# A change to a kernel

A Trainium2 kernel in raw Bass. Each change is traced through the code before it is run; then its result is given, and at the end why.

## The inputs

From the reference program:

~~~python
kernel_name = 'mk_adj_preln_d2_adj_r2_39f15f'
~~~

The reference program's inputs, by name, type and shape:

~~~text
x: float32 [32, 256, 512]
adj: float32 [256, 256]
L0_gnn_wq: float32 [256]
L0_gnn_wk: float32 [256]
L0_gnn_bm: float32 [256]
L1_gnn_W_lang: float32 [512, 512]
L1_gnn_W_grav: float32 [512, 512]
L1_gnn_W_V: float32 [512, 512]
L1_gnn_W_O: float32 [512, 512]
L1_gnn_gate_logit: float32 []
L1_gnn_log_sigma: float32 []
~~~

## The kernel

This version passes the check below. Parts that the changes do not touch are left out, as marked.

~~~python
import concourse.bass as bass
from concourse import mybir
from contextlib import ExitStack
def adjacency_two_layer_kernel(nc: bass.Bass, x, adj, adj_ext, bm, w_lang_t, w_grav_t, w_v, w_o_t,
                               gate_logit, log_sigma, out):
    fp32, fp32r = mybir.dt.float32, mybir.dt.float32r
    ALU = mybir.AluOpType
    ACT = mybir.ActivationFunctionType
    AX = mybir.AxisListType
    B, C, N = x.shape
    PAIRS = B // 2
    CB, NB = C // 128, N // 128
    LN_EPS, TINY = 1e-5, 1e-8
    SLOPE = 0.01
    CE = C + 2
    with ExitStack() as ctx:
        def sb(name, shape, dt=fp32):
            return ctx.enter_context(nc.sbuf_tensor(name, shape, dt))
        def sem(name):
            return ctx.enter_context(nc.semaphore(name))
        wl_hi, wl_lo = sb("wl_hi", [128, NB, N], fp32r), sb("wl_lo", [128, NB, N], fp32r)
        wg_hi, wg_lo = sb("wg_hi", [128, NB, N], fp32r), sb("wg_lo", [128, NB, N], fp32r)
        wov_hi, wov_lo = sb("wov_hi", [128, NB, N], fp32r), sb("wov_lo", [128, NB, N], fp32r)
        ae_hi, ae_lo = sb("ae_hi", [128, CB, CE], fp32r), sb("ae_lo", [128, CB, CE], fp32r)
        adjz = sb("adjz", [128, CB, C])
        bm_rows = sb("bm_rows", [128, C])
        ident = sb("ident", [128, 128])
# ... lines 28 to 32 left out
        h_hi, h_lo = sb("h_hi", [128, CB, N], fp32r), sb("h_lo", [128, CB, N], fp32r)
        hab = sb("hab", [128, 2, C])
        ha_hi, ha_lo = sb("ha_hi", [128, NB, C], fp32r), sb("ha_lo", [128, NB, C], fp32r)
        v_row = sb("v_row", [128, N])
        p_f = sb("p_f", [128, NB, N])
        p_hi, p_lo = sb("p_hi", [128, NB, N], fp32r), sb("p_lo", [128, NB, N], fp32r)
        p_sum = sb("p_sum", [128, N])
        rz_row = sb("rz_row", [128, N])
        x1 = sb("x1", [128, 2, CB, N])
        keep = sb("keep", [128, 2, CB, N])
        h2 = sb("h2", [128, 2, CB, N])
        ht_hi, ht_lo = sb("ht_hi", [128, NB, 2 * C], fp32r), sb("ht_lo", [128, NB, 2 * C], fp32r)
# ... lines 45 to 49 left out
        k_f = sb("k_f", [128, 2, CB, C])
# ... lines 51 to 57 left out
        qk = sb("qk", [128, 2, NB, 2])
# ... lines 59 to 62 left out
        col_a, col_b, col_v = sb("col_a", [128, 2, NB]), sb("col_b", [128, 2, NB]), sb("col_v", [128, 2, NB])
# ... lines 64 to 73 left out
        coef = sb("coef", [128, 2, 2, CB])
        bank = [ctx.enter_context(nc.psum_tensor(f"bank{j}", [128, 512], fp32)) for j in range(8)]
        ae_f = h2[:, 0, :, 0:CE]
        L0_BANK, SUM_BANK, L1_BANK = bank[0:2], bank[2:4], bank[4:8]
        HT_BANK = [L1_BANK[j] for j in (0, 1, 2, 3)]
        ZL_BANK = [L1_BANK[j] for j in (0, 1, 0, 1)]
        KT_BANK = [L1_BANK[j] for j in (2, 3)]
        V_BANK = [L1_BANK[j] for j in (2, 3, 0, 3)]
        GL_BANK = [L1_BANK[j] for j in (1, 2)]
        ZG_BANK = [L1_BANK[j] for j in (3, 0, 1, 2)]
        GG_BANK = [L1_BANK[j] for j in (0, 1)]
        ROW_BANK = [L1_BANK[j] for j in (2, 3)]
# ... lines 86 to 100 left out
        s_hhi = sem("s_hhi")
        s_hlo = sem("s_hlo")
        s_ha = sem("s_ha")
        s_hab = sem("s_hab")
        s_qk = sem("s_qk")
        s_hahi, s_halo = sem("s_hahi"), sem("s_halo")
# ... lines 107 to 112 left out
        s_vrow = sem("s_vrow")
        s_pf = sem("s_pf")
        s_phi, s_plo = sem("s_phi"), sem("s_plo")
        s_part = sem("s_part")
        s_num = sem("s_num")
        s_tt = sem("s_tt")
        s_zsum = sem("s_zsum")
        s_zinv = sem("s_zinv")
        s_rzt = sem("s_rzt")
        s_rz = sem("s_rz")
        s_y = sem("s_y")
        s_x1 = sem("s_x1")
        s_h2 = sem("s_h2")
        s_keep = sem("s_keep")
        s_ht = sem("s_ht")
        s_hthi, s_htlo = sem("s_hthi"), sem("s_htlo")
        s_zl, s_zg = sem("s_zl"), sem("s_zg")
        s_zhi, s_zlo = sem("s_zhi"), sem("s_zlo")
        s_v = sem("s_v")
        s_vhi, s_vlo = sem("s_vhi"), sem("s_vlo")
        s_gl, s_gg = sem("s_gl"), sem("s_gg")
        s_glc, s_ggc = sem("s_glc"), sem("s_ggc")
# ... lines 135 to 138 left out
        s_rows = sem("s_rows")
# ... lines 140 to 145 left out
        s_coef = sem("s_coef")
        s_ks = sem("s_ks")
# ... lines 148 to 153 left out
        def run(eng, step):
            step(-1, False, False, True, True)
            step(0, False, True, True, True)
            with eng.Fori(1, PAIRS - 2) as i:
                step(i, True, True, True, True)
            step(PAIRS - 2, True, True, True, False)
            step(PAIRS - 1, True, True, False, False)
            step(PAIRS, True, False, False, False)
# ... lines 162 to 165 left out
            def load(p, b):
                sp.dma_start(x_in[:, b], x_v[bass.ds(2 * p + b, 1)].rearrange("b p t n -> p (b t) n")
                             ).then_inc(s_xin[b], 16)
            def store(i, b):
                sp.wait_ge(s_out, 4 * i + 2 * b + 2)
                sp.dma_start(out_v[bass.ds(2 * i + b, 1)].rearrange("b p t n -> p (b t) n"), keep[:, b]
                             ).then_inc(s_stored[b], 16)
# ... lines 173 to 187 left out
            def step(i, late, l1, l0, ahead):
                p = i + 1
                for b in range(2):
                    if late:
                        store(i - 1, b)
                    if ahead:
                        sp.wait_ge(s_x1, 2 * p + b + 1)
                        load(p + 1, b)
# ... lines 196 to 209 left out
            def norm_scale(layer, p, b):
                n = 2 * p + b + 1
                j = 2 * layer + b
                pool.wait_ge(s_var[layer], n)
                pool.tensor_tensor(rstd[:, j], var[:, j], minus_half[:], ALU.pow).then_inc(s_rstd[layer], 1)
                pool.wait_ge(s_rstd[layer], n)
                pool.tensor_tensor(nmr[:, j], nmean[:, j], rstd[:, j], ALU.mult).then_inc(s_nmr[layer], 1)
            def h_low(p, b):
                pool.wait_ge(s_hhi, 2 * p + b + 1)
                pool.wait_ge(s_ha, 8 * p + 4 * b)
                pool.tensor_tensor(h_lo[:], h[:], h_hi[:].bitcast(fp32), ALU.subtract).then_inc(s_hlo, 1)
# ... lines 221 to 229 left out
            def mask_scaled(i, b):
                pool.wait_ge(s_rows, 2 * i + b + 1)
                for t in range(CB):
                    last = pool.tensor_tensor(k_f[:, b, t], adjz[:, t], rows[:, b, 0], ALU.mult)
                last.then_inc(s_mrn, 1)
            def inverse_norm(i, b):
                pool.wait_ge(s_sqlm, 2 * i + b + 1)
                pool.tensor_tensor(r_norm[:, b], sq_lm[:, b], minus_half[:], ALU.pow).then_inc(s_rn, 1)
            def step(i, late, l1, l0, ahead):
                p = i + 1
                if late:
                    mask_scaled(i - 1, 0)
                    mask_scaled(i - 1, 1)
                if l0:
                    p_total(p, 0)
                    norm_scale(0, p, 1)
                    h_low(p, 1)
                    norm_scale(1, p, 0)
                if l1:
                    inverse_norm(i, 0)
                    inverse_norm(i, 1)
                if l0:
                    p_total(p, 1)
                if ahead:
                    norm_scale(0, p + 1, 0)
                    h_low(p + 1, 0)
                if l0:
                    norm_scale(1, p, 1)
# ... lines 258 to 261 left out
        def _(act):
            def copy(o, i):
                return act.activation(o, i, ACT.Copy)
# ... lines 265 to 268 left out
            def h_make(p, b):
                n = 2 * p + b
                act.wait_ge(s_xin[b], 16 * p + 16)
                act.wait_ge(s_nmr[0], n + 1)
                act.wait_ge(s_hlo, n)
                for t in range(CB):
                    last = act.activation(h[:, t], x_in[:, b, t], ACT.Relu, scale=rstd[:, b, t:t + 1],
                                          bias=nmr[:, b, t:t + 1])
                last.then_inc(s_h, 1)
                act.wait_ge(s_h, n + 1)
                act.wait_ge(s_ha, 8 * p + 4 * b)
                copy(h_hi[:], h[:]).then_inc(s_hhi, 1)
            def ha_high(p, b, blocks=range(NB)):
                act.wait_ge(s_num, 4 * p + 2 * b)
                for j in blocks:
                    act.wait_ge(s_hab, 8 * p + 4 * b + j + 1)
                    copy(ha_hi[:, j], hab[:, j % 2]).then_inc(s_hahi, 1)
            def columns(p, b):
                act.wait_ge(s_arg, 2 * p + b + 1)
                act.activation(col_v[:, b], k_pos[:, b], ACT.Exp, scale=SLOPE - 1.0)
                act.activation(col_a[:, b], q_less[:, b], ACT.Exp)
                act.activation(col_b[:, b], q_less[:, b], ACT.Exp, scale=SLOPE).then_inc(s_cols, 1)
            def v_rows(p, b):
                act.wait_ge(s_vt, 2 * p + b + 1)
                act.wait_ge(s_pf, 8 * p + 4 * b)
                copy(v_row[:], L0_BANK[1][:]).then_inc(s_vrow, 1)
            def p_high(p, b):
                act.wait_ge(s_num, 4 * p + 2 * b)
                for j in range(NB):
                    act.wait_ge(s_pf, 8 * p + 4 * b + j + 1)
                    copy(p_hi[:, j], p_f[:, j]).then_inc(s_phi, 1)
            def rz_rows(p, b):
                act.wait_ge(s_rzt, 2 * p + b + 1)
                act.wait_ge(s_y, 4 * p + 2 * b)
                copy(rz_row[:], L0_BANK[1][:]).then_inc(s_rz, 1)
            def h2_make(p, b):
                act.wait_ge(s_nmr[1], 2 * p + b + 1)
                act.wait_ge(s_x1, 2 * p + b + 1)
                act.wait_ge(s_ht, 4 * p)
                for t in range(CB):
                    last = act.activation(h2[:, b, t], x1[:, b, t], ACT.Relu, scale=rstd[:, 2 + b, t:t + 1],
                                          bias=nmr[:, 2 + b, t:t + 1])
                last.then_inc(s_h2, 1)
            def ht_high(i, blocks):
                for f in blocks:
                    act.wait_ge(s_ht, 4 * i + f + 1)
                    act.wait_ge(s_v, 4 * i)
                    act.wait_ge(s_zg, 4 * i)
                    copy(ht_hi[:, :, f * 128:(f + 1) * 128],
                         HT_BANK[f][:].rearrange("p (t n) -> p t n", t=NB)).then_inc(s_hthi, 1)
            def z_high(i, kind, e, s_z, psum):
                act.wait_ge(s_z, 4 * i + e + 1)
                if kind == 0:
                    act.wait_ge(s_gg, 2 * i)
                else:
                    act.wait_ge(s_gl, 2 * i + 2)
                copy(z_hi[:, e], psum[:]).then_inc(s_zhi, 1)
            def v_high(i, f, late):
                act.wait_ge(s_v, 4 * i + f + 1)
                if late:
                    act.wait_ge(s_kv, 4 * i - 2 + f // 2 * 2)
                copy(v_hi[:, f], V_BANK[f][:]).then_inc(s_vhi, 1)
            def gram_copy(i, b, g, psum, s_g, s_copied):
                act.wait_ge(s_g, 2 * i + b + 1)
                act.wait_ge(s_k, 4 * i)
                copy(g[:, b].rearrange("p t n -> p (t n)"), psum[:]).then_inc(s_copied, 1)
            def kt_high(i, b):
                act.wait_ge(s_kt, 2 * i + b + 1)
                act.wait_ge(s_kv, 4 * i)
                copy(kt_hi[:, b].rearrange("p t n -> p (t n)"), KT_BANK[b][:]).then_inc(s_kthi, 1)
            def row_copy(i, b):
                act.wait_ge(s_bc, 2 * i + b + 1)
                act.wait_ge(s_mrn, 2 * i)
                act.wait_ge(s_dist, 2 * i)
                copy(rows[:, b].rearrange("p t n -> p (t n)"), ROW_BANK[b][:]).then_inc(s_rows, 1)
            def exponentials(i, b):
                act.wait_ge(s_dist, 2 * i + b + 1)
                act.wait_ge(s_csq, 2 * i + b + 1)
                act.wait_ge(s_gate, 7)
                for t in range(CB):
                    act.activation(g_g[:, b, t], g_g[:, b, t], ACT.Exp, scale=sig[:, 4:5],
                                   bias=c_sq[:, b, t:t + 1]).then_inc(s_exp, 1)
            def keep_copy(i, b):
                act.wait_ge(s_x1, 2 * i + b + 1)
                act.wait_ge(s_stored[b], 16 * i)
                copy(keep[:, b], x1[:, b]).then_inc(s_keep, 1)
            def step(i, late, l1, l0, ahead):
                p = i + 1
                if l0:
                    ha_high(p, 0, (0, 1))
                if l1:
                    ht_high(i, (0, 1))
                if late:
                    row_copy(i - 1, 0)
                    row_copy(i - 1, 1)
                if l0:
                    ha_high(p, 0, (2,))
                if l1:
                    ht_high(i, (2, 3))
                if l0:
                    ha_high(p, 0, (3,))
                if late:
                    exponentials(i - 1, 0)
                if l1:
                    z_high(i, 0, 0, s_zl, ZL_BANK[0])
                if l0:
                    columns(p, 0)
                if late:
                    exponentials(i - 1, 1)
                if l1:
                    z_high(i, 0, 1, s_zl, ZL_BANK[1])
                    z_high(i, 0, 2, s_zl, ZL_BANK[2])
                if l0:
                    v_rows(p, 0)
                if late:
                    kt_high(i - 1, 0)
                if l0:
                    p_high(p, 0)
                if l1:
                    z_high(i, 0, 3, s_zl, ZL_BANK[3])
                    v_high(i, 0, late)
                if l0:
                    h_make(p, 1)
                if late:
                    kt_high(i - 1, 1)
                if l1:
                    keep_copy(i, 0)
                    v_high(i, 1, late)
                if l0:
                    rz_rows(p, 0)
                if l0:
                    ha_high(p, 1)
                if l1:
                    v_high(i, 2, late)
                if l0:
# ... lines 404 to 412 left out
                if l1:
                    z_high(i, 1, 0, s_zg, ZG_BANK[0])
                if l0:
                    p_high(p, 1)
                if l1:
                    z_high(i, 1, 1, s_zg, ZG_BANK[1])
                    keep_copy(i, 1)
# ... lines 420 to 447 left out
        def _(pe):
            def three(o, a_hi, a_lo, b_hi, b_lo, first, last):
                pe.matmul(o, a_hi, b_hi, start=first, stop=False)
                pe.matmul(o, a_hi, b_lo, start=False, stop=False)
                return pe.matmul(o, a_lo, b_hi, start=False, stop=last)
            def column_to_row(o, col):
                return pe.transpose(o, col.to_broadcast([128, 128]), ident[:])
            def adj_h(p, b, blocks=range(NB)):
                pe.wait_ge(s_hlo, 2 * p + b + 1)
                pe.wait_ge(s_hhi, 2 * p + b + 1)
                for j in blocks:
                    if j == 0:
                        pe.wait_ge(s_zsum, 2 * p + b)
                    elif j == 1:
                        pe.wait_ge(s_rz, 2 * p + b)
                    else:
                        pe.wait_ge(s_hab, 8 * p + 4 * b + j - 1)
                        pe.wait_ge(s_qk, 8 * p + 4 * b + j - 1)
                    for t in range(CB):
                        m = slice(j * 128, (j + 1) * 128)
                        mm = three(L0_BANK[j % 2][:, 0:CE], h_hi[:, t, m], h_lo[:, t, m],
                                   ae_hi[:, t], ae_lo[:, t], t == 0, t == CB - 1)
                    mm.then_inc(s_ha, 1)
            def q_row(p, b):
                pe.wait_ge(s_qtop, 2 * p + b + 1)
                column_to_row(L0_BANK[0][:, 0:128], q_top[:, b:b + 1]).then_inc(s_qt, 1)
            def v_to_row(p, b):
                pe.wait_ge(s_cols, 2 * p + b + 1)
                for j in range(NB):
                    mm = column_to_row(L0_BANK[1][:, j * 128:(j + 1) * 128], col_v[:, b, j:j + 1])
                mm.then_inc(s_vt, 1)
# ... lines 479 to 492 left out
            def total(p, b):
                pe.wait_ge(s_part, 6 * p + 3 * b + 3)
                pe.wait_ge(s_qmax, 2 * p + b + 1)
                for j in range(NB):
                    mm = pe.transpose(L0_BANK[0][:, j * 128:(j + 1) * 128], p_sum[:, j * 128:(j + 1) * 128], ident[:])
                mm.then_inc(s_tt, 1)
            def rz_to_row(p, b):
                pe.wait_ge(s_zinv, 2 * p + b + 1)
                pe.wait_ge(s_vrow, 2 * p + b + 1)
                for j in range(NB):
                    mm = column_to_row(L0_BANK[1][:, j * 128:(j + 1) * 128], z_inv[:, b, j:j + 1])
                mm.then_inc(s_rzt, 1)
            def h2_transpose(i, blocks):
                for f in blocks:
                    b, t = divmod(f, CB)
                    pe.wait_ge(s_h2, 2 * i + b + 1)
                    pe.wait_ge(s_ggc if f < 2 else s_rows, 2 * i)
                    for d in range(NB):
                        mm = pe.transpose(HT_BANK[f][:, d * 128:(d + 1) * 128],
                                          h2[:, b, t, d * 128:(d + 1) * 128], ident[:])
                    mm.then_inc(s_ht, 1)
            def z_block(e, hi, lo, psum, s_z):
                m = slice(e * 128, (e + 1) * 128)
                for d in range(NB):
                    mm = three(psum[:], hi[:, d, m], lo[:, d, m], ht_hi[:, d], ht_lo[:, d], d == 0, d == NB - 1)
                mm.then_inc(s_z, 1)
            def v_block(f):
                m = slice(f * 128, (f + 1) * 128)
                for d in range(NB):
                    mm = three(V_BANK[f][:], ht_hi[:, d, m], ht_lo[:, d, m], wov_hi[:, d], wov_lo[:, d],
                               d == 0, d == NB - 1)
                mm.then_inc(s_v, 1)
# ... lines 525 to 533 left out
            def rows_of(i, b):
                pe.wait_ge(s_rn, 2 * i + b + 1)
                pe.wait_ge(s_sqg, 4 * i + 2 * b + 2)
                pe.wait_ge(s_vlo, 4 * i + 4)
                for t in range(CB):
                    column_to_row(ROW_BANK[b][:, t * 128:(t + 1) * 128], r_norm[:, b, t:t + 1])
                    mm = column_to_row(ROW_BANK[b][:, C + t * 128:C + (t + 1) * 128], sq_g[:, b, t:t + 1])
                mm.then_inc(s_bc, 1)
            def k_transpose(i, b):
                pe.wait_ge(s_k, 4 * i + 2 * b + 2)
                for mb in range(CB):
                    for t in range(CB):
                        mm = pe.transpose(KT_BANK[b][:, mb * C + t * 128:mb * C + (t + 1) * 128],
                                          k_f[:, b, t, mb * 128:(mb + 1) * 128], ident[:])
                mm.then_inc(s_kt, 1)
# ... lines 549 to 558 left out
            def step(i, late, l1, l0, ahead):
                p = i + 1
                if l0:
                    adj_h(p, 0, (0, 1))
                if l1:
                    h2_transpose(i, (0, 1))
                if late:
                    rows_of(i - 1, 0)
                    rows_of(i - 1, 1)
                if l0:
                    adj_h(p, 0, (2,))
                if l1:
                    h2_transpose(i, (2, 3))
                if l0:
                    adj_h(p, 0, (3,))
                if l1:
                    pe.wait_ge(s_htlo, 4 * i + 4)
                    z_block(0, wl_hi, wl_lo, ZL_BANK[0], s_zl)
                if l0:
# ... lines 578 to 605 left out
                    v_block(1)
                if l0:
                    rz_to_row(p, 0)
                    adj_h(p, 1)
                if late:
                    if not l0:
                        pe.wait_ge(s_out, 4 * i - 2)
# ... lines 613 to 659 left out
        def _(dve):
            def minus_hi(o, f, hi):
                return dve.tensor_tensor(o, f, hi.bitcast(fp32), ALU.subtract)
            def stats(layer, src, p, b):
# ... lines 664 to 682 left out
                                  ).then_inc(s_mv[layer], 1)
                dve.wait_ge(s_mv[layer], 2 * n + 2)
                dve.tensor_tensor(var[:, j], mv[:, j, 3], mv[:, j, 4], ALU.add).then_inc(s_var[layer], 1)
            def ha_drain(p, b, blocks=range(NB)):
                def low(j):
                    n = 8 * p + 4 * b + j + 1
                    dve.wait_ge(s_hahi, n)
                    minus_hi(ha_lo[:, j], hab[:, j % 2], ha_hi[:, j]).then_inc(s_halo, 1)
                for j in blocks:
                    n = 8 * p + 4 * b + j + 1
                    dve.wait_ge(s_ha, n)
                    if j >= 2:
                        dve.wait_ge(s_halo, n - 2)
                    dve.tensor_tensor(hab[:, j % 2], L0_BANK[j % 2][:, 0:C], bm_rows[:], ALU.add).then_inc(s_hab, 1)
                    dve.tensor_copy(qk[:, b, j], L0_BANK[j % 2][:, C:CE]).then_inc(s_qk, 1)
                    if j > blocks[0]:
                        low(j - 1)
                low(blocks[-1])
                if blocks[-1] < NB - 1:
                    return
                dve.wait_ge(s_qk, 8 * p + 4 * b + 4)
                dve.tensor_reduce(q_top[:, b:b + 1], qk[:, b, :, 0], AX.X, ALU.max).then_inc(s_qtop, 1)
            def arguments(p, b):
                n = 2 * p + b + 1
                dve.wait_ge(s_qt, n)
                dve.tensor_reduce(q_max[:, b:b + 1], L0_BANK[0][:, 0:128], AX.X, ALU.max).then_inc(s_qmax, 1)
                dve.wait_ge(s_qmax, n)
                dve.tensor_scalar(q_less[:, b], qk[:, b, :, 0], q_max[:, b:b + 1], None, ALU.subtract)
                dve.tensor_scalar(k_pos[:, b], qk[:, b, :, 1], q_max[:, b:b + 1], 0.0, ALU.add, ALU.max
                                  ).then_inc(s_arg, 1)
            def p_make(p, b):
                dve.wait_ge(s_vrow, 2 * p + b + 1)
                dve.wait_ge(s_phi, 8 * p + 4 * b)
                dve.wait_ge(s_plo, 8 * p + 4 * b)
                dve.wait_ge(s_part, 6 * p + 3 * b)
                for j in range(NB):
                    dve.tensor_scalar(p_f[:, j], v_row[:], col_b[:, b, j:j + 1], col_a[:, b, j:j + 1],
                                      ALU.mult, ALU.max).then_inc(s_pf, 1)
            def p_low(p, b):
                dve.wait_ge(s_num, 4 * p + 2 * b)
                for j in range(NB):
                    dve.wait_ge(s_phi, 8 * p + 4 * b + j + 1)
                    minus_hi(p_lo[:, j], p_f[:, j], p_hi[:, j]).then_inc(s_plo, 1)
            def z_column(p, b):
                n = 2 * p + b + 1
                dve.wait_ge(s_tt, n)
                dve.tensor_reduce(z_sum[:, b], L0_BANK[0][:].rearrange("p (t n) -> p t n", t=NB), AX.X, ALU.add
                                  ).then_inc(s_zsum, 1)
                dve.wait_ge(s_zsum, n)
                dve.reciprocal(z_inv[:, b], z_sum[:, b]).then_inc(s_zinv, 1)
            def residual(p, b, l1):
                n = 2 * p + b
                dve.wait_ge(s_rz, n + 1)
                if l1:
                    dve.wait_ge(s_keep, n - 1)
                for o in range(CB):
                    dve.wait_ge(s_num, 2 * n + o + 1)
                    dve.scalar_tensor_tensor(out=x1[:, b, o], in0=SUM_BANK[o][:], scalar=0.0, in1=rz_row[:],
                                             op0=ALU.max, op1=ALU.mult).then_inc(s_y, 1)
                dve.wait_ge(s_y, 2 * n + 2)
                dve.tensor_tensor(x1[:, b], x1[:, b], x_in[:, b], ALU.add).then_inc(s_x1, 1)
            def ht_low(i, blocks):
                for f in blocks:
                    dve.wait_ge(s_hthi, 4 * i + f + 1)
                    m = slice(f * 128, (f + 1) * 128)
                    minus_hi(ht_lo[:, :, m], HT_BANK[f][:].rearrange("p (t n) -> p t n", t=NB),
                             ht_hi[:, :, m]).then_inc(s_htlo, 1)
            def z_low(i, kind, e, psum):
                dve.wait_ge(s_zhi, 8 * i + 4 * kind + e + 1)
                minus_hi(z_lo[:, e], psum[:], z_hi[:, e]).then_inc(s_zlo, 1)
            def v_low(i, f):
                dve.wait_ge(s_vhi, 4 * i + f + 1)
                minus_hi(v_lo[:, f], V_BANK[f][:], v_hi[:, f]).then_inc(s_vlo, 1)
# ... lines 756 to 765 left out
            def guard(i, b):
                dve.wait_ge(s_sql, 4 * i + 2 * b + 2)
                dve.tensor_scalar(sq_lm[:, b], sq_l[:, b], TINY * TINY, None, ALU.max).then_inc(s_sqlm, 1)
            def kernels_raw(i, b):
                dve.wait_ge(s_mrn, 2 * i + b + 1)
                for t in range(CB):
                    dve.scalar_tensor_tensor(out=k_f[:, b, t], in0=g_l[:, b, t], scalar=0.0, in1=k_f[:, b, t],
                                             op0=ALU.max, op1=ALU.mult,
                                             accum_out=deg[:, b, 0, t:t + 1]).then_inc(s_kl, 1)
            def distances(i, b):
                dve.wait_ge(s_rows, 2 * i + b + 1)
                dve.wait_ge(s_sqg, 4 * i + 2 * b + 2)
                for t in range(CB):
                    last = dve.scalar_tensor_tensor(out=g_g[:, b, t], in0=g_g[:, b, t], scalar=-2.0,
                                                    in1=rows[:, b, 1], op0=ALU.mult, op1=ALU.add)
                last.then_inc(s_dist, 1)
                dve.tensor_scalar(c_sq[:, b], sq_g[:, b], sig[:, 4:5], None, ALU.mult).then_inc(s_csq, 1)
            def kernels(i, b):
                n = 4 * i + 2 * b
                for t in range(CB):
                    dve.wait_ge(s_exp, n + t + 1)
                    dve.scalar_tensor_tensor(out=g_g[:, b, t], in0=g_g[:, b, t], scalar=1.0, in1=adjz[:, t],
                                             op0=ALU.min, op1=ALU.mult,
                                             accum_out=deg[:, b, 1, t:t + 1]).then_inc(s_kg, 1)
                dve.wait_ge(s_kl, n + 2)
                dve.wait_ge(s_kg, n + 2)
                dve.tensor_tensor(deg2[:, b, 0], deg[:, b, 0], r_norm[:, b], ALU.mult)
                dve.tensor_copy(deg2[:, b, 1], deg[:, b, 1]).then_inc(s_deg, 1)
                dve.wait_ge(s_deg, 6 * i + 3 * b + 1)
                dve.tensor_scalar(deg3[:, b], deg2[:, b], TINY, None, ALU.max).then_inc(s_deg, 1)
                dve.wait_ge(s_deg, 6 * i + 3 * b + 2)
                dve.reciprocal(deg_inv[:, b], deg3[:, b]).then_inc(s_deg, 1)
                dve.wait_ge(s_deg, 6 * i + 3 * b + 3)
                dve.scalar_tensor_tensor(out=coef[:, b, 0], in0=deg_inv[:, b, 0], scalar=gate[:, 3:4],
                                         in1=r_norm[:, b], op0=ALU.mult, op1=ALU.mult)
                dve.tensor_scalar(coef[:, b, 1], deg_inv[:, b, 1], gate[:, 4:5], None, ALU.mult
                                  ).then_inc(s_coef, 1)
                dve.wait_ge(s_coef, 2 * i + b + 1)
                for t in range(CB):
                    dve.tensor_scalar(k_f[:, b, t], k_f[:, b, t], coef[:, b, 0, t:t + 1], None, ALU.mult
                                      ).then_inc(s_ks, 1)
                for t in range(CB):
                    dve.wait_ge(s_ks, n + t + 1)
                    dve.scalar_tensor_tensor(out=k_f[:, b, t], in0=g_g[:, b, t], scalar=coef[:, b, 1, t:t + 1],
                                             in1=k_f[:, b, t], op0=ALU.mult, op1=ALU.add).then_inc(s_k, 1)
            def kt_low(i, b):
                dve.wait_ge(s_kthi, 2 * i + b + 1)
                minus_hi(kt_lo[:, b].rearrange("p t n -> p (t n)"), KT_BANK[b][:],
                         kt_hi[:, b].rearrange("p t n -> p (t n)")).then_inc(s_ktlo, 1)
            def output(i, b):
                dve.wait_ge(s_keep, 2 * i + b + 1)
                for t in range(CB):
                    dve.wait_ge(s_kv, 4 * i + 2 * b + t + 1)
                    dve.tensor_tensor(keep[:, b, t], SUM_BANK[t][:], keep[:, b, t], ALU.add).then_inc(s_out, 1)
            def step(i, late, l1, l0, ahead):
                p = i + 1
                if l0:
                    ha_drain(p, 0, (0, 1))
                if l1:
                    ht_low(i, (0, 1))
                if l0:
                    ha_drain(p, 0, (2,))
                if l1:
                    ht_low(i, (2, 3))
                if l0:
                    ha_drain(p, 0, (3,))
                if late:
                    distances(i - 1, 0)
                    kernels_raw(i - 1, 0)
                if l1:
                    z_low(i, 0, 0, ZL_BANK[0])
                if l0:
                    arguments(p, 0)
                if late:
                    kernels(i - 1, 0)
                    distances(i - 1, 1)
                    kernels_raw(i - 1, 1)
                if l1:
                    z_low(i, 0, 1, ZL_BANK[1])
                    z_low(i, 0, 2, ZL_BANK[2])
                if l0:
                    p_make(p, 0)
                if late:
                    kt_low(i - 1, 0)
                if l0:
                    p_low(p, 0)
                if l1:
                    z_low(i, 0, 3, ZL_BANK[3])
                if late:
                    output(i - 1, 0)
                    kernels(i - 1, 1)
                if l1:
                    v_low(i, 0)
                if l0:
# ... lines 860 to 864 left out
                if l1:
                    v_low(i, 1)
                if l0:
                    residual(p, 0, l1)
                    ha_drain(p, 1)
                if late:
                    output(i - 1, 1)
                if l1:
# ... lines 873 to 882 left out
                    guard(i, 1)
                    z_low(i, 1, 0, ZG_BANK[0])
                if l0:
                    p_make(p, 1)
                    p_low(p, 1)
                if l1:
                    z_low(i, 1, 1, ZG_BANK[1])
                if ahead:
# ... lines 891 to 895 left out
                if l1:
                    z_low(i, 1, 3, ZG_BANK[3])
                if l0:
                    residual(p, 1, l1)
                if l1:
                    v_low(i, 3)
                if l0:
# ... lines 903 to 933 left out
def kernel(x, adj, L0_gnn_wq, L0_gnn_wk, L0_gnn_bm, L1_gnn_W_lang, L1_gnn_W_grav, L1_gnn_W_V, L1_gnn_W_O,
# ... lines 935 to 952 left out
    args = [nc.dram_tensor(f"{n}_dram", a.shape, mybir.dt.from_np(a.dtype), kind="ExternalInput").ap()
            for n, a in arrays.items()]
    out = nc.dram_tensor("out_dram", x.shape, mybir.dt.from_np(np.dtype("float32")), kind="ExternalOutput").ap()
# ... lines 956 to 959 left out
~~~

## The check

Each version is built for the chip and then run in the instruction-level simulator with its race detector on. The run must end, and the outputs must be finite and agree with the reference within bounds. A version can fail by a data race, a semaphore race, a deadlock, NaN or inf, wrong values, a read of memory that it has not written, or a refusal by the build. The simulator fills memory that was never written with NaN and refuses most reads of bytes that still belong to an earlier tile.

## Change 1, to the kernel above

~~~diff
--- before.py
+++ after.py
@@ -278,11 +278,10 @@
                 act.wait_ge(s_h, n + 1)
                 act.wait_ge(s_ha, 8 * p + 4 * b)
                 copy(h_hi[:], h[:]).then_inc(s_hhi, 1)
-            def ha_high(p, b, blocks=range(NB)):
+            def ha_high(p, b, j):
                 act.wait_ge(s_num, 4 * p + 2 * b)
-                for j in blocks:
-                    act.wait_ge(s_hab, 8 * p + 4 * b + j + 1)
-                    copy(ha_hi[:, j], hab[:, j % 2]).then_inc(s_hahi, 1)
+                act.wait_ge(s_hab, 8 * p + 4 * b + j + 1)
+                copy(ha_hi[:, j], hab[:, j % 2]).then_inc(s_hahi, 1)
             def columns(p, b):
                 act.wait_ge(s_arg, 2 * p + b + 1)
                 act.activation(col_v[:, b], k_pos[:, b], ACT.Exp, scale=SLOPE - 1.0)
@@ -292,11 +291,10 @@
                 act.wait_ge(s_vt, 2 * p + b + 1)
                 act.wait_ge(s_pf, 8 * p + 4 * b)
                 copy(v_row[:], L0_BANK[1][:]).then_inc(s_vrow, 1)
-            def p_high(p, b):
+            def p_high(p, b, j):
                 act.wait_ge(s_num, 4 * p + 2 * b)
-                for j in range(NB):
-                    act.wait_ge(s_pf, 8 * p + 4 * b + j + 1)
-                    copy(p_hi[:, j], p_f[:, j]).then_inc(s_phi, 1)
+                act.wait_ge(s_pf, 8 * p + 4 * b + j + 1)
+                copy(p_hi[:, j], p_f[:, j]).then_inc(s_phi, 1)
             def rz_rows(p, b):
                 act.wait_ge(s_rzt, 2 * p + b + 1)
                 act.wait_ge(s_y, 4 * p + 2 * b)
@@ -309,13 +307,12 @@
                     last = act.activation(h2[:, b, t], x1[:, b, t], ACT.Relu, scale=rstd[:, 2 + b, t:t + 1],
                                           bias=nmr[:, 2 + b, t:t + 1])
                 last.then_inc(s_h2, 1)
-            def ht_high(i, blocks):
-                for f in blocks:
-                    act.wait_ge(s_ht, 4 * i + f + 1)
-                    act.wait_ge(s_v, 4 * i)
-                    act.wait_ge(s_zg, 4 * i)
-                    copy(ht_hi[:, :, f * 128:(f + 1) * 128],
-                         HT_BANK[f][:].rearrange("p (t n) -> p t n", t=NB)).then_inc(s_hthi, 1)
+            def ht_high(i, f):
+                act.wait_ge(s_ht, 4 * i + f + 1)
+                act.wait_ge(s_v, 4 * i)
+                act.wait_ge(s_zg, 4 * i)
+                copy(ht_hi[:, :, f * 128:(f + 1) * 128],
+                     HT_BANK[f][:].rearrange("p (t n) -> p t n", t=NB)).then_inc(s_hthi, 1)
             def z_high(i, kind, e, s_z, psum):
                 act.wait_ge(s_z, 4 * i + e + 1)
                 if kind == 0:
@@ -348,6 +345,11 @@
                 for t in range(CB):
                     act.activation(g_g[:, b, t], g_g[:, b, t], ACT.Exp, scale=sig[:, 4:5],
                                    bias=c_sq[:, b, t:t + 1]).then_inc(s_exp, 1)
+            def k_scaled(i, b):
+                act.wait_ge(s_coef, 2 * i + b + 1)
+                for t in range(CB):
+                    act.activation(k_f[:, b, t], k_f[:, b, t], ACT.Copy, scale=coef[:, b, 0, t:t + 1]
+                                   ).then_inc(s_ks, 1)
             def keep_copy(i, b):
                 act.wait_ge(s_x1, 2 * i + b + 1)
                 act.wait_ge(s_stored[b], 16 * i)
@@ -355,18 +357,21 @@
             def step(i, late, l1, l0, ahead):
                 p = i + 1
                 if l0:
-                    ha_high(p, 0, (0, 1))
-                if l1:
-                    ht_high(i, (0, 1))
+                    ha_high(p, 0, 0)
+                    ha_high(p, 0, 1)
+                if l1:
+                    ht_high(i, 0)
+                    ht_high(i, 1)
                 if late:
                     row_copy(i - 1, 0)
                     row_copy(i - 1, 1)
                 if l0:
-                    ha_high(p, 0, (2,))
-                if l1:
-                    ht_high(i, (2, 3))
-                if l0:
-                    ha_high(p, 0, (3,))
+                    ha_high(p, 0, 2)
+                if l1:
+                    ht_high(i, 2)
+                    ht_high(i, 3)
+                if l0:
+                    ha_high(p, 0, 3)
                 if late:
                     exponentials(i - 1, 0)
                 if l1:
@@ -381,15 +386,20 @@
                 if l0:
                     v_rows(p, 0)
                 if late:
+                    k_scaled(i - 1, 0)
                     kt_high(i - 1, 0)
                 if l0:
-                    p_high(p, 0)
+                    p_high(p, 0, 0)
+                    p_high(p, 0, 1)
+                    p_high(p, 0, 2)
+                    p_high(p, 0, 3)
                 if l1:
                     z_high(i, 0, 3, s_zl, ZL_BANK[3])
                     v_high(i, 0, late)
                 if l0:
                     h_make(p, 1)
                 if late:
+                    k_scaled(i - 1, 1)
                     kt_high(i - 1, 1)
                 if l1:
                     keep_copy(i, 0)
@@ -397,7 +407,10 @@
                 if l0:
                     rz_rows(p, 0)
                 if l0:
-                    ha_high(p, 1)
+                    ha_high(p, 1, 0)
+                    ha_high(p, 1, 1)
+                    ha_high(p, 1, 2)
+                    ha_high(p, 1, 3)
                 if l1:
                     v_high(i, 2, late)
                 if l0:
@@ -413,7 +426,10 @@
                 if l1:
                     z_high(i, 1, 0, s_zg, ZG_BANK[0])
                 if l0:
-                    p_high(p, 1)
+                    p_high(p, 1, 0)
+                    p_high(p, 1, 1)
+                    p_high(p, 1, 2)
+                    p_high(p, 1, 3)
                 if l1:
                     z_high(i, 1, 1, s_zg, ZG_BANK[1])
                     keep_copy(i, 1)
@@ -452,22 +468,22 @@
                 return pe.matmul(o, a_lo, b_hi, start=False, stop=last)
             def column_to_row(o, col):
                 return pe.transpose(o, col.to_broadcast([128, 128]), ident[:])
-            def adj_h(p, b, blocks=range(NB)):
-                pe.wait_ge(s_hlo, 2 * p + b + 1)
-                pe.wait_ge(s_hhi, 2 * p + b + 1)
-                for j in blocks:
-                    if j == 0:
-                        pe.wait_ge(s_zsum, 2 * p + b)
-                    elif j == 1:
-                        pe.wait_ge(s_rz, 2 * p + b)
-                    else:
-                        pe.wait_ge(s_hab, 8 * p + 4 * b + j - 1)
-                        pe.wait_ge(s_qk, 8 * p + 4 * b + j - 1)
-                    for t in range(CB):
-                        m = slice(j * 128, (j + 1) * 128)
-                        mm = three(L0_BANK[j % 2][:, 0:CE], h_hi[:, t, m], h_lo[:, t, m],
-                                   ae_hi[:, t], ae_lo[:, t], t == 0, t == CB - 1)
-                    mm.then_inc(s_ha, 1)
+            def adj_h(p, b, j):
+                if j == 0:
+                    pe.wait_ge(s_hlo, 2 * p + b + 1)
+                    pe.wait_ge(s_hhi, 2 * p + b + 1)
+                if j == 0:
+                    pe.wait_ge(s_zsum, 2 * p + b)
+                elif j == 1:
+                    pe.wait_ge(s_rz, 2 * p + b)
+                else:
+                    pe.wait_ge(s_hab, 8 * p + 4 * b + j - 1)
+                    pe.wait_ge(s_qk, 8 * p + 4 * b + j - 1)
+                for t in range(CB):
+                    m = slice(j * 128, (j + 1) * 128)
+                    mm = three(L0_BANK[j % 2][:, 0:CE], h_hi[:, t, m], h_lo[:, t, m],
+                               ae_hi[:, t], ae_lo[:, t], t == 0, t == CB - 1)
+                mm.then_inc(s_ha, 1)
             def q_row(p, b):
                 pe.wait_ge(s_qtop, 2 * p + b + 1)
                 column_to_row(L0_BANK[0][:, 0:128], q_top[:, b:b + 1]).then_inc(s_qt, 1)
@@ -502,15 +518,14 @@
                 for j in range(NB):
                     mm = column_to_row(L0_BANK[1][:, j * 128:(j + 1) * 128], z_inv[:, b, j:j + 1])
                 mm.then_inc(s_rzt, 1)
-            def h2_transpose(i, blocks):
-                for f in blocks:
-                    b, t = divmod(f, CB)
-                    pe.wait_ge(s_h2, 2 * i + b + 1)
-                    pe.wait_ge(s_ggc if f < 2 else s_rows, 2 * i)
-                    for d in range(NB):
-                        mm = pe.transpose(HT_BANK[f][:, d * 128:(d + 1) * 128],
-                                          h2[:, b, t, d * 128:(d + 1) * 128], ident[:])
-                    mm.then_inc(s_ht, 1)
+            def h2_transpose(i, f):
+                b, t = divmod(f, CB)
+                pe.wait_ge(s_h2, 2 * i + b + 1)
+                pe.wait_ge(s_ggc if f < 2 else s_rows, 2 * i)
+                for d in range(NB):
+                    mm = pe.transpose(HT_BANK[f][:, d * 128:(d + 1) * 128],
+                                      h2[:, b, t, d * 128:(d + 1) * 128], ident[:])
+                mm.then_inc(s_ht, 1)
             def z_block(e, hi, lo, psum, s_z):
                 m = slice(e * 128, (e + 1) * 128)
                 for d in range(NB):
@@ -559,18 +574,21 @@
             def step(i, late, l1, l0, ahead):
                 p = i + 1
                 if l0:
-                    adj_h(p, 0, (0, 1))
-                if l1:
-                    h2_transpose(i, (0, 1))
+                    adj_h(p, 0, 0)
+                    adj_h(p, 0, 1)
+                if l1:
+                    h2_transpose(i, 0)
+                    h2_transpose(i, 1)
                 if late:
                     rows_of(i - 1, 0)
                     rows_of(i - 1, 1)
                 if l0:
-                    adj_h(p, 0, (2,))
-                if l1:
-                    h2_transpose(i, (2, 3))
-                if l0:
-                    adj_h(p, 0, (3,))
+                    adj_h(p, 0, 2)
+                if l1:
+                    h2_transpose(i, 2)
+                    h2_transpose(i, 3)
+                if l0:
+                    adj_h(p, 0, 3)
                 if l1:
                     pe.wait_ge(s_htlo, 4 * i + 4)
                     z_block(0, wl_hi, wl_lo, ZL_BANK[0], s_zl)
@@ -606,7 +624,10 @@
                     v_block(1)
                 if l0:
                     rz_to_row(p, 0)
-                    adj_h(p, 1)
+                    adj_h(p, 1, 0)
+                    adj_h(p, 1, 1)
+                    adj_h(p, 1, 2)
+                    adj_h(p, 1, 3)
                 if late:
                     if not l0:
                         pe.wait_ge(s_out, 4 * i - 2)
@@ -683,23 +704,17 @@
                                   ).then_inc(s_mv[layer], 1)
                 dve.wait_ge(s_mv[layer], 2 * n + 2)
                 dve.tensor_tensor(var[:, j], mv[:, j, 3], mv[:, j, 4], ALU.add).then_inc(s_var[layer], 1)
-            def ha_drain(p, b, blocks=range(NB)):
-                def low(j):
-                    n = 8 * p + 4 * b + j + 1
-                    dve.wait_ge(s_hahi, n)
-                    minus_hi(ha_lo[:, j], hab[:, j % 2], ha_hi[:, j]).then_inc(s_halo, 1)
-                for j in blocks:
-                    n = 8 * p + 4 * b + j + 1
-                    dve.wait_ge(s_ha, n)
-                    if j >= 2:
-                        dve.wait_ge(s_halo, n - 2)
-                    dve.tensor_tensor(hab[:, j % 2], L0_BANK[j % 2][:, 0:C], bm_rows[:], ALU.add).then_inc(s_hab, 1)
-                    dve.tensor_copy(qk[:, b, j], L0_BANK[j % 2][:, C:CE]).then_inc(s_qk, 1)
-                    if j > blocks[0]:
-                        low(j - 1)
-                low(blocks[-1])
-                if blocks[-1] < NB - 1:
-                    return
+            def ha_take(p, b, j):
+                n = 8 * p + 4 * b + j + 1
+                dve.wait_ge(s_ha, n)
+                if j >= 2:
+                    dve.wait_ge(s_halo, n - 2)
+                dve.tensor_tensor(hab[:, j % 2], L0_BANK[j % 2][:, 0:C], bm_rows[:], ALU.add).then_inc(s_hab, 1)
+                dve.tensor_copy(qk[:, b, j], L0_BANK[j % 2][:, C:CE]).then_inc(s_qk, 1)
+            def ha_low(p, b, j):
+                dve.wait_ge(s_hahi, 8 * p + 4 * b + j + 1)
+                minus_hi(ha_lo[:, j], hab[:, j % 2], ha_hi[:, j]).then_inc(s_halo, 1)
+            def q_tops(p, b):
                 dve.wait_ge(s_qk, 8 * p + 4 * b + 4)
                 dve.tensor_reduce(q_top[:, b:b + 1], qk[:, b, :, 0], AX.X, ALU.max).then_inc(s_qtop, 1)
             def arguments(p, b):
@@ -710,19 +725,18 @@
                 dve.tensor_scalar(q_less[:, b], qk[:, b, :, 0], q_max[:, b:b + 1], None, ALU.subtract)
                 dve.tensor_scalar(k_pos[:, b], qk[:, b, :, 1], q_max[:, b:b + 1], 0.0, ALU.add, ALU.max
                                   ).then_inc(s_arg, 1)
-            def p_make(p, b):
-                dve.wait_ge(s_vrow, 2 * p + b + 1)
-                dve.wait_ge(s_phi, 8 * p + 4 * b)
-                dve.wait_ge(s_plo, 8 * p + 4 * b)
-                dve.wait_ge(s_part, 6 * p + 3 * b)
-                for j in range(NB):
-                    dve.tensor_scalar(p_f[:, j], v_row[:], col_b[:, b, j:j + 1], col_a[:, b, j:j + 1],
-                                      ALU.mult, ALU.max).then_inc(s_pf, 1)
-            def p_low(p, b):
+            def p_make(p, b, j):
+                if j == 0:
+                    dve.wait_ge(s_vrow, 2 * p + b + 1)
+                    dve.wait_ge(s_phi, 8 * p + 4 * b)
+                    dve.wait_ge(s_plo, 8 * p + 4 * b)
+                    dve.wait_ge(s_part, 6 * p + 3 * b)
+                dve.tensor_scalar(p_f[:, j], v_row[:], col_b[:, b, j:j + 1], col_a[:, b, j:j + 1],
+                                  ALU.mult, ALU.max).then_inc(s_pf, 1)
+            def p_low(p, b, j):
                 dve.wait_ge(s_num, 4 * p + 2 * b)
-                for j in range(NB):
-                    dve.wait_ge(s_phi, 8 * p + 4 * b + j + 1)
-                    minus_hi(p_lo[:, j], p_f[:, j], p_hi[:, j]).then_inc(s_plo, 1)
+                dve.wait_ge(s_phi, 8 * p + 4 * b + j + 1)
+                minus_hi(p_lo[:, j], p_f[:, j], p_hi[:, j]).then_inc(s_plo, 1)
             def z_column(p, b):
                 n = 2 * p + b + 1
                 dve.wait_ge(s_tt, n)
@@ -730,23 +744,23 @@
                                   ).then_inc(s_zsum, 1)
                 dve.wait_ge(s_zsum, n)
                 dve.reciprocal(z_inv[:, b], z_sum[:, b]).then_inc(s_zinv, 1)
-            def residual(p, b, l1):
+            def relu_over_z(p, b, o, l1):
                 n = 2 * p + b
                 dve.wait_ge(s_rz, n + 1)
                 if l1:
                     dve.wait_ge(s_keep, n - 1)
-                for o in range(CB):
-                    dve.wait_ge(s_num, 2 * n + o + 1)
-                    dve.scalar_tensor_tensor(out=x1[:, b, o], in0=SUM_BANK[o][:], scalar=0.0, in1=rz_row[:],
-                                             op0=ALU.max, op1=ALU.mult).then_inc(s_y, 1)
+                dve.wait_ge(s_num, 2 * n + o + 1)
+                dve.scalar_tensor_tensor(out=x1[:, b, o], in0=SUM_BANK[o][:], scalar=0.0, in1=rz_row[:],
+                                         op0=ALU.max, op1=ALU.mult).then_inc(s_y, 1)
+            def residual(p, b):
+                n = 2 * p + b
                 dve.wait_ge(s_y, 2 * n + 2)
                 dve.tensor_tensor(x1[:, b], x1[:, b], x_in[:, b], ALU.add).then_inc(s_x1, 1)
-            def ht_low(i, blocks):
-                for f in blocks:
-                    dve.wait_ge(s_hthi, 4 * i + f + 1)
-                    m = slice(f * 128, (f + 1) * 128)
-                    minus_hi(ht_lo[:, :, m], HT_BANK[f][:].rearrange("p (t n) -> p t n", t=NB),
-                             ht_hi[:, :, m]).then_inc(s_htlo, 1)
+            def ht_low(i, f):
+                dve.wait_ge(s_hthi, 4 * i + f + 1)
+                m = slice(f * 128, (f + 1) * 128)
+                minus_hi(ht_lo[:, :, m], HT_BANK[f][:].rearrange("p (t n) -> p t n", t=NB),
+                         ht_hi[:, :, m]).then_inc(s_htlo, 1)
             def z_low(i, kind, e, psum):
                 dve.wait_ge(s_zhi, 8 * i + 4 * kind + e + 1)
                 minus_hi(z_lo[:, e], psum[:], z_hi[:, e]).then_inc(s_zlo, 1)
@@ -780,13 +794,15 @@
                                                     in1=rows[:, b, 1], op0=ALU.mult, op1=ALU.add)
                 last.then_inc(s_dist, 1)
                 dve.tensor_scalar(c_sq[:, b], sq_g[:, b], sig[:, 4:5], None, ALU.mult).then_inc(s_csq, 1)
-            def kernels(i, b):
+            def kernels_masked(i, b):
                 n = 4 * i + 2 * b
                 for t in range(CB):
                     dve.wait_ge(s_exp, n + t + 1)
                     dve.scalar_tensor_tensor(out=g_g[:, b, t], in0=g_g[:, b, t], scalar=1.0, in1=adjz[:, t],
                                              op0=ALU.min, op1=ALU.mult,
                                              accum_out=deg[:, b, 1, t:t + 1]).then_inc(s_kg, 1)
+            def coefficients(i, b):
+                n = 4 * i + 2 * b
                 dve.wait_ge(s_kl, n + 2)
                 dve.wait_ge(s_kg, n + 2)
                 dve.tensor_tensor(deg2[:, b, 0], deg[:, b, 0], r_norm[:, b], ALU.mult)
@@ -800,10 +816,8 @@
                                          in1=r_norm[:, b], op0=ALU.mult, op1=ALU.mult)
                 dve.tensor_scalar(coef[:, b, 1], deg_inv[:, b, 1], gate[:, 4:5], None, ALU.mult
                                   ).then_inc(s_coef, 1)
-                dve.wait_ge(s_coef, 2 * i + b + 1)
-                for t in range(CB):
-                    dve.tensor_scalar(k_f[:, b, t], k_f[:, b, t], coef[:, b, 0, t:t + 1], None, ALU.mult
-                                      ).then_inc(s_ks, 1)
+            def k_sum(i, b):
+                n = 4 * i + 2 * b
                 for t in range(CB):
                     dve.wait_ge(s_ks, n + t + 1)
                     dve.scalar_tensor_tensor(out=k_f[:, b, t], in0=g_g[:, b, t], scalar=coef[:, b, 1, t:t + 1],
@@ -820,15 +834,23 @@
             def step(i, late, l1, l0, ahead):
                 p = i + 1
                 if l0:
-                    ha_drain(p, 0, (0, 1))
-                if l1:
-                    ht_low(i, (0, 1))
-                if l0:
-                    ha_drain(p, 0, (2,))
-                if l1:
-                    ht_low(i, (2, 3))
-                if l0:
-                    ha_drain(p, 0, (3,))
+                    ha_take(p, 0, 0)
+                    ha_take(p, 0, 1)
+                    ha_low(p, 0, 0)
+                    ha_low(p, 0, 1)
+                if l1:
+                    ht_low(i, 0)
+                    ht_low(i, 1)
+                if l0:
+                    ha_take(p, 0, 2)
+                    ha_low(p, 0, 2)
+                if l1:
+                    ht_low(i, 2)
+                    ht_low(i, 3)
+                if l0:
+                    ha_take(p, 0, 3)
+                    ha_low(p, 0, 3)
+                    q_tops(p, 0)
                 if late:
                     distances(i - 1, 0)
                     kernels_raw(i - 1, 0)
@@ -837,23 +859,33 @@
                 if l0:
                     arguments(p, 0)
                 if late:
-                    kernels(i - 1, 0)
+                    kernels_masked(i - 1, 0)
+                    coefficients(i - 1, 0)
+                    k_sum(i - 1, 0)
                     distances(i - 1, 1)
                     kernels_raw(i - 1, 1)
                 if l1:
                     z_low(i, 0, 1, ZL_BANK[1])
                     z_low(i, 0, 2, ZL_BANK[2])
                 if l0:
-                    p_make(p, 0)
+                    p_make(p, 0, 0)
+                    p_make(p, 0, 1)
+                    p_make(p, 0, 2)
+                    p_make(p, 0, 3)
                 if late:
                     kt_low(i - 1, 0)
                 if l0:
-                    p_low(p, 0)
+                    p_low(p, 0, 0)
+                    p_low(p, 0, 1)
+                    p_low(p, 0, 2)
+                    p_low(p, 0, 3)
                 if l1:
                     z_low(i, 0, 3, ZL_BANK[3])
                 if late:
                     output(i - 1, 0)
-                    kernels(i - 1, 1)
+                    kernels_masked(i - 1, 1)
+                    coefficients(i - 1, 1)
+                    k_sum(i - 1, 1)
                 if l1:
                     v_low(i, 0)
                 if l0:
@@ -865,8 +897,18 @@
                 if l1:
                     v_low(i, 1)
                 if l0:
-                    residual(p, 0, l1)
-                    ha_drain(p, 1)
+                    relu_over_z(p, 0, 0, l1)
+                    relu_over_z(p, 0, 1, l1)
+                    residual(p, 0)
+                    ha_take(p, 1, 0)
+                    ha_take(p, 1, 1)
+                    ha_low(p, 1, 0)
+                    ha_take(p, 1, 2)
+                    ha_low(p, 1, 1)
+                    ha_take(p, 1, 3)
+                    ha_low(p, 1, 2)
+                    ha_low(p, 1, 3)
+                    q_tops(p, 1)
                 if late:
                     output(i - 1, 1)
                 if l1:
@@ -883,8 +925,14 @@
                     guard(i, 1)
                     z_low(i, 1, 0, ZG_BANK[0])
                 if l0:
-                    p_make(p, 1)
-                    p_low(p, 1)
+                    p_make(p, 1, 0)
+                    p_make(p, 1, 1)
+                    p_make(p, 1, 2)
+                    p_make(p, 1, 3)
+                    p_low(p, 1, 0)
+                    p_low(p, 1, 1)
+                    p_low(p, 1, 2)
+                    p_low(p, 1, 3)
                 if l1:
                     z_low(i, 1, 1, ZG_BANK[1])
                 if ahead:
@@ -896,7 +944,9 @@
                 if l1:
                     z_low(i, 1, 3, ZG_BANK[3])
                 if l0:
-                    residual(p, 1, l1)
+                    relu_over_z(p, 1, 0, l1)
+                    relu_over_z(p, 1, 1, l1)
+                    residual(p, 1)
                 if l1:
                     v_low(i, 3)
                 if l0:
~~~

### Trace

1. The hunks, in order.
- ACT `ha_high`, `p_high`, `ht_high`: block loops become one call per block. Buffers hab, ha_hi, p_f, p_hi, ht_hi; semaphores s_num, s_hab, s_hahi, s_pf, s_phi, s_ht, s_v, s_zg, s_hthi.
- ACT, new `k_scaled(i, b)`: waits s_coef, reads and writes `k_f[:, b, t]` with scale `coef[:, b, 0, t:t + 1]`, raises s_ks.
- ACT `step`: calls unrolled; `k_scaled(i - 1, 0)` placed before `kt_high(i - 1, 0)`, `k_scaled(i - 1, 1)` before `kt_high(i - 1, 1)`.
- PE `adj_h`, `h2_transpose`: one block per call; the s_hlo and s_hhi waits stand only under `j == 0`. L0_BANK, HT_BANK, s_ha, s_ht.
- DVE `ha_drain` splits into `ha_take`, `ha_low`, `q_tops`; `p_make` and `p_low` take j; `residual` splits into `relu_over_z` and `residual`; `ht_low` takes f.
- DVE `kernels` splits into `kernels_masked`, `coefficients`, `k_sum`. The s_coef wait and the loop that scaled k_f leave this engine.
- DVE `step`: calls unrolled.

2. The ha pieces on DVE, before and after. Old `ha_drain(p, 0, (0, 1))` ran take 0, take 1, low 0, low 1; the new calls give the same order. For b = 1 the old loop gave take 0, take 1, low 0, take 2, low 1, take 3, low 2, low 3, and the new list is identical. At p = 0, b = 1, j = 2, n = 7 and `dve.wait_ge(s_halo, n - 2)` wants 5: four from b = 0 plus low 0. The slot hab[:, 0] is free by then. At j = 3 the value wanted is 6, supplied by low 1. `q_tops` keeps the wait for s_qk at 4 * (2p + b + 1). Nothing moved here.

3. PE waits. Does `adj_h(p, 0, 2)` lose protection of h_hi and h_lo? The PE queue has already passed `pe.wait_ge(s_hlo, 2 * p + b + 1)` in `adj_h(p, 0, 0)`, and semaphore values here only rise. The ACT rewrite of h_hi in `h_make(p, 1)` waits `s_ha >= 8p + 4`, that is, all four blocks of b = 0. The dropped repetition costs nothing. `h2_transpose(i, f)` keeps both waits for each f.

4. `p_make`, `p_low`, `p_high`. The four waits at j = 0 precede all four writes, in one consecutive run of calls. For p = 1, b = 0 the values are s_phi 8, s_plo 8 and s_part 6, as before. `p_low` and `p_high` repeat `wait_ge(s_num, 4 * p + 2 * b)`, which no call lowers. `relu_over_z` keeps s_rz, s_keep and s_num, and `residual` keeps `s_y >= 2n + 2` before the add into x1. Increment counts are unchanged: two s_y per (p, b), one s_x1.

5. Legality of the new ACT instruction. Input and output are fp32 SBUF, and the scale is a [128, 1] column of coef. The Trainium skill's page on the ScalarE activation LUTs gives scale as an immediate or a per-partition [128, 1] pointer operand, so the operand form is allowed. The bytes of coef come from `coefficients`, whose last instruction raises s_coef; `k_scaled(0, 0)` waits for 1. The page puts VectorE among the strict FIFO queues, and the unsignalled write of coef[:, b, 0] sits directly before the signalled one. The values of k_f before it come from `kernels_raw`, covered by `dve.wait_ge(s_kl, n + 2)` ahead of the s_coef increment. In `k_sum`, coef[:, b, 1] and the scaled k_f are reached through s_ks. Data order is sound provided the instruction is reached.

6. Is it reached? The scaling used to be local to DVE; now DVE waits on ACT in the middle of its late work. Take the first late step, i = 1, so i - 1 = 0. Steps -1 and 0 have late False and touch none of s_dist, s_exp, s_coef or s_ks.

DVE queue in that step, late parts: `distances(0, 0)` (s_dist becomes 1), `kernels_raw(0, 0)`, `kernels_masked(0, 0)`, `coefficients(0, 0)` (s_coef becomes 1), `k_sum(0, 0)`, and only then `distances(0, 1)`.

ACT queue, late parts: row copies, `exponentials(0, 0)`, `exponentials(0, 1)`, later `v_rows(p, 0)`, then `k_scaled(0, 0)`.

7. Values at each stop. `exponentials(0, 0)` waits for s_dist >= 1 and s_csq >= 1, which `distances(0, 0)` supplies. It raises s_exp to 2, so `kernels_masked(0, 0)`, wanting 1 and 2, goes through, and `coefficients(0, 0)` follows.

`k_sum(0, 0)` has n = 0 and its first wait is `dve.wait_ge(s_ks, n + t + 1)` = 1. The printed s_ks increments stand only in `k_scaled`, so the value is 0 until ACT gets there.

ACT, before that, must pass `exponentials(0, 1)`: `act.wait_ge(s_dist, 2 * i + b + 1)` = 2. The second s_dist increment is `last.then_inc(s_dist, 1)` in `distances(0, 1)`, behind `k_sum(0, 0)` on DVE. s_dist stays at 1.

8. Can either queue step around? Both wait within their own instruction streams, and the skill describes ACT and DVE as strict FIFO. Could an omitted part of `step` help? The printed stretch of DVE `step` from `distances(i - 1, 0)` to `distances(i - 1, 1)` is unbroken, and so is ACT `step` from `exponentials(i - 1, 0)` to `k_scaled(i - 1, 0)`. The gaps come later in both. The cycle closes: DVE wants s_ks 1 from ACT, ACT wants s_dist 2 from DVE.

9. A middle trip, i = 5, would want s_dist 10 with 9 present and s_ks 17 with 16 present, the same shape. The final step, with l1 and l0 False, still has both exponentials ahead of `k_scaled`. For b = 1, `k_sum(i - 1, 1)` needs `k_scaled(i - 1, 1)`. On ACT that stands after `v_high(i, 0, late)` and `h_make(p, 1)`; no matching inversion shows in the printed lines, but the run does not get there.

10. Weighing. The regrouped helpers keep their orders and waits, and the new operand is legal with its data ordered. The ACT/DVE cycle does not depend on timing and is met in the first late step, before any instruction of `k_scaled` could race or give a wrong number. The forecast is a deadlock, with DVE in `k_sum(0, 0)` and ACT in `exponentials(0, 1)`.

Verdict before the run: it deadlocks (chance of passing: 2 in 100).

### Result

The version deadlocked.

~~~text
DeadlockException: Deadlock detected!
simulate(): machine quiescent with 15 timeline(s) still parked — deadlock:
  Core 0: DVE waits for ACT, ACT waits for DVE.
  The program has branches, so an instruction said to be still to come may never run.
  Core 0: DVE is stuck at I-4053 (TensorScalarPtr, kernel.py:823): s_ks (Sem185) is 0 and must be >= 1. ACT I-805 (Activation, kernel.py:351) would add 1, but comes 9 instructions after I-792, where ACT is stuck; 15 more instructions would add to it.
  Core 0: ACT is stuck at I-792 (EventSemaphore, just before kernel.py:346): s_dist (Sem180) is 1 and must be >= 2. DVE I-4007 (TensorScalarPtr, kernel.py:793) adds 1 on each pass of its loop, and DVE is stuck in that loop at I-4053; 7 more instructions would add to it.
  Core 0: SP is stuck at I-4889 (FusedRegOps, just before kernel.py:171): s_out (Sem191) 
~~~

## Why change 1 failed

Another version passed the same check. Against the failing version:

~~~diff
--- before.py
+++ after.py
@@ -379,6 +379,7 @@
                 if l0:
                     columns(p, 0)
                 if late:
+                    k_scaled(i - 1, 0)
                     exponentials(i - 1, 1)
                 if l1:
                     z_high(i, 0, 1, s_zl, ZL_BANK[1])
@@ -386,7 +387,6 @@
                 if l0:
                     v_rows(p, 0)
                 if late:
-                    k_scaled(i - 1, 0)
                     kt_high(i - 1, 0)
                 if l0:
                     p_high(p, 0, 0)
@@ -396,10 +396,11 @@
                 if l1:
                     z_high(i, 0, 3, s_zl, ZL_BANK[3])
                     v_high(i, 0, late)
+                if late:
+                    k_scaled(i - 1, 1)
                 if l0:
                     h_make(p, 1)
                 if late:
-                    k_scaled(i - 1, 1)
                     kt_high(i - 1, 1)
                 if l1:
                     keep_copy(i, 0)
~~~

Rule, from the code: an engine's waits block everything after them in its stream, so a producer placed behind a wait that needs its consumer can never run.

The change took the `s_ks` increments from DVE and gave them to ACT's `k_scaled`. In the first late step (i = 1), DVE runs `distances(0, 0)`, making `s_dist` 1, then reaches `k_sum(0, 0)`, where `dve.wait_ge(s_ks, n + t + 1)` wants 1 and finds 0. ACT would supply it in `k_scaled(0, 0)`, but that stands after `exponentials(0, 1)`, whose `act.wait_ge(s_dist, 2 * i + b + 1)` wants 2. The second increment is in `distances(0, 1)`, behind `k_sum(0, 0)`. The message names both stops: I-4053 and I-792. Before the change DVE scaled `k_f` itself, so the same `s_dist` wait was harmless.

Hunks 1 and 2 move `k_scaled(i - 1, 0)` ahead of `exponentials(i - 1, 1)`. The `s_coef` it waits for needs `exponentials(i - 1, 0)`, which ACT has already passed, and not `exponentials(i - 1, 1)`, so the cycle is cured. Hunk 3 puts `k_scaled(i - 1, 1)` ahead of `h_make(p, 1)`; whether the old order closed a second cycle depends on left-out `stats` calls, and the failing run stopped before reaching it.

A chip would hang too: the Trainium skill's page on debugging hangs lists unsatisfiable semaphore waits as a cause, and no timing meets these two.

The trace in hindsight. The forecast was right. Steps 6 to 8 decided it; the values in step 7 (`s_ks` 0 against 1, `s_dist` 1 against 2) are those of the message, and step 9's 10 against 9 and 17 against 16 recount correctly for i = 5. Step 5 does misattribute one point: the page on the ScalarE activation LUTs does not call VectorE's queue strict FIFO; the pages on TensorE and PSUM do.

Step 5 took the unsignalled write of `coef[:, b, 0]` as complete from strict FIFO and the signalled write directly after it, whose `s_coef` ACT waits for. The message settles nothing there, and the repaired version keeps that write order.

Step 9's remark on b = 1 covers printed lines only: `h_make(p, 1)` waits for `s_nmr[0]`, whose chain runs through left-out DVE `stats` calls. The result leaves that open.

To carry over. When work between two waits moves to another engine, list both engines' calls in order and check that the new producer stands ahead of every wait whose increment comes after the consumer.
